# A change to a kernel

A Trainium2 kernel in raw Bass. Each change is traced through the code before it is run; then its result is given, and at the end why.

## The inputs

The reference program's inputs, by name, type and shape:

~~~text
x: float32 [2, 1024, 512]
ctx_1024: float32 [2, 2048, 512]
g_xattn: float32 [1]
g_ffn: float32 [1]
L0_xattn_cos: float32 [2048, 32]
L0_xattn_sin: float32 [2048, 32]
L0_xattn_ln_lat_g: float32 [512]
L0_xattn_ln_lat_b: float32 [512]
L0_xattn_ln_ctx_g: float32 [512]
L0_xattn_ln_ctx_b: float32 [512]
L0_xattn_Wq: float32 [512, 1024]
L0_xattn_Wkv: float32 [512, 2048]
L0_xattn_Wo: float32 [1024, 512]
L0_xattn_bo: float32 [512]
L0_ffn_rhs: float32 [512, 512]
~~~

## The kernel

This version passes the check below. Parts that the changes do not touch are left out, as marked.

~~~python
from contextlib import ExitStack
import concourse.bass as bass
from concourse import mybir
F32 = mybir.dt.float32
F32R = mybir.dt.float32r
BF16 = mybir.dt.bfloat16
ALU = mybir.AluOpType
ACT = mybir.ActivationFunctionType
AX = mybir.AxisListType
P = 128
BATCH = 2
NQ = 1024
NS = 2048
DIM = 512
HEADS = 16
DHEAD = 64
HALF = DHEAD // 2
INNER = HEADS * DHEAD
KT = DIM // P
CH = 512
CT = CH // P
QCH = BATCH * NQ // CH
CCH = BATCH * NS // CH
QUADS = HEADS // 4
PAIRS = HEADS // 2
ALLPAIRS = BATCH * PAIRS
STEPS = NS // P
OT = INNER // P
EPS = 1e-5
SCALE = DHEAD**-0.5
CLIP_LOW = 1.670170079024566e-05
CLIP_HIGH = 59874.14171519782
INT8_MAX = 127.0
ROUND = 12582912.0
def flamingo_kernel(
    nc: bass.Bass,
    x: bass.AP,
    context: bass.AP,
    g_xattn: bass.AP,
    g_ffn: bass.AP,
    cos_t: bass.AP,
    sin_t: bass.AP,
    affines: bass.AP,
    wq: bass.AP,
    wkv: bass.AP,
    wo: bass.AP,
    bo: bass.AP,
    rhs_t: bass.AP,
    out: bass.AP,
):
    q_scr = nc.dram_tensor("q_scr", (BATCH, INNER, 2, NQ), F32, kind="Internal").ap()
    k_scr = nc.dram_tensor("k_scr", (BATCH, QUADS, 4, 4, HALF, NS), F32, kind="Internal").ap()
    v_scr = nc.dram_tensor("v_scr", (BATCH * NS, INNER), F32, kind="Internal").ap()
    sum_scr = nc.dram_tensor("sum_scr", (ALLPAIRS, 2, NQ), F32, kind="Internal").ap()
    rec_scr = nc.dram_tensor("rec_scr", (ALLPAIRS, 2, NQ), F32, kind="Internal").ap()
    o_scr = nc.dram_tensor("o_scr", (BATCH, INNER, NQ), F32, kind="Internal").ap()
    with ExitStack() as ctx:
        sb, _, sem = tools(nc, ctx)
        ident = sb("ident", [P, P])
        ident_bf = sb("ident_bf", [P, P], BF16)
        ones = sb("ones", [P, P])
        eps_col = sb("eps_col", [P, 1])
        gates = sb("gates", [P, 2])
        gate_tanh = sb("gate_tanh", [P, 2])
        with ExitStack() as early:
            esb, _, _ = tools(nc, early)
            w_stage = esb("w_stage", [P, 2, 2048])
            raw = esb("raw", [P, 2, CT, DIM])
            tok = esb("tok", [P, KT, CH])
        k_st = [sb("k_st0", [P, 2, NS], F32R)]
        q_st = [sb("q_st0", [P, 2, 2, NQ], F32R)]
        v_st = [sb("v_st0", [P, STEPS, P])]
        kqv_in = [sem(f"kqv_in{i}") for i in range(2)]
        v_stored = [sem(f"v_stored{i}") for i in range(CT)]
        def load_pair(sp, slot, b, quad, j, pair):
            for a in range(2):
                sp.dma_start(k_st[slot][:, a, :].bitcast(F32), k_scr[b, quad, j + a, :, :, :]).then_inc(kqv_in[slot], 16)
                for twice in range(2):
                    sp.dma_start(q_st[slot][twice * DHEAD:(twice + 1) * DHEAD, a, :, :].bitcast(F32),
                                 q_scr[b, bass.ds(pair * P + a * DHEAD, DHEAD), :, :]).then_inc(kqv_in[slot], 16)
            sp.dma_start(v_st[slot][:, :, :],
                         v_scr[bass.ds(b * NS, NS), bass.ds(pair * P, P)].rearrange("(t p) d -> p t d", p=P)
                         ).then_inc(kqv_in[slot], 16)
        with ExitStack() as stage:
            projections(nc, stage, x, context, cos_t, sin_t, affines, wq, wkv, q_scr, k_scr, v_scr,
                        ident, ident_bf, ones, eps_col, g_xattn, g_ffn, gates, gate_tanh, w_stage, raw, tok, load_pair,
                        v_stored)
        with ExitStack() as scratch:
            ssb, _, _ = tools(nc, scratch)
            rhs_raw = ssb("rhs_raw", [P, KT, DIM])
            rhs_int = ssb("rhs_int", [P, KT, DIM], BF16)
            diag = ssb("diag", [P, KT, P])
            bo_row = ssb("bo_row", [P, DIM])
        late = Late(sb, sem)
        ends = PairEnds(late, sum_scr, rec_scr, o_scr)
        with ExitStack() as stage:
            attention(nc, stage, load_pair, k_st, q_st, v_st, kqv_in, v_stored, late, ends, gate_tanh, wo, bo, rhs_t,
                      rhs_raw, rhs_int, diag, bo_row, o_scr, ident, ident_bf, ones)
        with ExitStack() as stage:
            output(nc, stage, x, o_scr, out, late, ends, gate_tanh, ident_bf, eps_col)
class Late:
    def __init__(self, sb, sem):
        self.o_in = sb("o_in", [P, 2, OT, P])
        self.o_hi = sb("o_hi", [P, 2, OT, P], F32R)
        self.wo_hi = sb("wo_hi", [P, OT, DIM], F32R)
        self.wo_lo = sb("wo_lo", [P, OT, DIM], F32R)
        self.rhs_qt = sb("rhs_qt", [P, KT, DIM], BF16)
        self.scale_row = sb("scale_row", [P, DIM])
        self.bo_gated = sb("bo_gated", [P, DIM])
        self.o_raw = sb("o_raw", [P, NQ])
        self.o_out = sb("o_out", [P, NQ])
        self.recip = sb("recip", [P, NQ])
        self.sum_row = sb("sum_row", [P, NQ])
        self.sum_sq = sb("sum_sq", [P, 2, NQ // P])
        self.rec_sq = sb("rec_sq", [P, 2, NQ // P])
        self.o_loaded = [sem(f"o_loaded{i}") for i in range(2)]
        self.o_hi_made = sem("o_hi_made3")
        self.sum_copied = sem("sum_copied")
        self.sum_stored = sem("sum_stored")
        self.sum_in = sem("sum_in")
        self.rec_made = sem("rec_made")
        self.rec_stored = sem("rec_stored")
        self.rec_in = sem("rec_in")
        self.o_copied = sem("o_copied")
        self.o_made = sem("o_made")
        self.o_stored = sem("o_stored")
class PairEnds:
    def __init__(self, late, sum_scr, rec_scr, o_scr):
        self.late, self.sum_scr, self.rec_scr, self.o_scr = late, sum_scr, rec_scr, o_scr
    def store_sums(self, sp, n):
        late = self.late
        sp.wait_ge(late.sum_copied, n + 1)
        sp.dma_start(self.sum_scr[n], late.sum_row[0:P:DHEAD, :]).then_inc(late.sum_stored, 16)
    def load_sums(self, sp, n):
        late = self.late
        sp.wait_ge(late.sum_stored, 16 * (n + 1))
        sp.dma_start(late.sum_sq[:, :, :], self.sum_scr[n].rearrange("a (p j) -> p a j", p=P)
                     ).then_inc(late.sum_in, 16)
    def store_reciprocals(self, sp, n):
        late = self.late
        sp.wait_ge(late.rec_made, n + 1)
        sp.dma_start(self.rec_scr[n].rearrange("a (p j) -> p a j", p=P), late.rec_sq[:, :, :]
                     ).then_inc(late.rec_stored, 16)
    def load_reciprocals(self, sp, n):
        late = self.late
        sp.wait_ge(late.rec_stored, 16 * (n + 1))
        for a in range(2):
            sp.dma_start(late.recip[a * DHEAD:(a + 1) * DHEAD, :],
                         self.rec_scr[n, a:a + 1, :].broadcast_to((DHEAD, NQ))).then_inc(late.rec_in, 16)
    def fetch_reciprocals(self, sp, n):
        for step in (self.store_sums, self.load_sums, self.store_reciprocals, self.load_reciprocals):
            step(sp, n)
    def store_output(self, sp, n, b, pair):
        late = self.late
        sp.wait_ge(late.o_made, 2 * (n + 1))
        sp.dma_start(self.o_scr[b, bass.ds(pair * P, P), :], late.o_out[:, :]).then_inc(late.o_stored, 16)
    def reciprocals(self, dve, n):
        late = self.late
        dve.wait_ge(late.sum_in, 16 * (n + 1))
        if not isinstance(n, int) or n >= 1:
            dve.wait_ge(late.rec_stored, 16 * n)
        dve.reciprocal(late.rec_sq[:, :, :], late.sum_sq[:, :, :]).then_inc(late.rec_made, 1)
    def normalise(self, eng, n, half):
        late = self.late
        cols = slice(half * NQ // 2, (half + 1) * NQ // 2)
        if half == 0:
            eng.wait_ge(late.rec_in, 32 * (n + 1))
            eng.wait_ge(late.o_copied, n + 1)
            if not isinstance(n, int) or n >= 1:
                eng.wait_ge(late.o_stored, 16 * n)
        eng.tensor_tensor(late.o_out[:, cols], late.o_raw[:, cols], late.recip[:, cols], ALU.mult
                          ).then_inc(late.o_made, 1)
def tools(nc, ctx):
    def sb(name, shape, dt=F32):
        return ctx.enter_context(nc.sbuf_tensor(name, shape, dt))
    def ps(name, shape, dt=F32):
        return ctx.enter_context(nc.psum_tensor(name, shape, dt))
    def sem(name):
        return ctx.enter_context(nc.semaphore(name))
    return sb, ps, sem
def split_product(pe, acc, stationary, moving, waits=((), (), ())):
    terms = [(s, m) for a, b in ((0, 0), (1, 0), (0, 1))
             for s, m in zip(stationary[a], moving[b], strict=True)]
    for n, (s, m) in enumerate(terms):
        if n % KT == 0:
            for sem, value in waits[n // KT]:
                pe.wait_ge(sem, value)
        last = pe.matmul(acc, s, m, start=(n == 0), stop=(n == len(terms) - 1))
    return last
def projections(nc, ctx, x, context, cos_t, sin_t, affines, wq, wkv, q_scr, k_scr, v_scr,
                ident, ident_bf, ones, eps_col, g_xattn, g_ffn, gates, gate_tanh, w_stage, raw, tok, load_pair,
                v_stored):
    sb, ps, sem = tools(nc, ctx)
    WST = 2
    gains = sb("gains", [P, 4, KT])
    moments = sb("moments", [P, CT, 6])
    spacer = sb("spacer", [P, 1])
    warm = sb("warm", [P, 2])
    meanvar = sb("meanvar", [P, CT, 2])
    std = sb("std", [P, CT])
    rstd = sb("rstd", [P, CT])
    tok_hi = sb("tok_hi", [P, 2, KT, CH], F32R)
    tok_lo = sb("tok_lo", [P, 2, KT, CH], F32R)
    wkv_hi = sb("wkv_hi", [P, KT, 2 * INNER], F32R)
    QSLOT = 4
# ... lines 206 to 219 left out
    rope = sb("rope", [P, 2, 2, CH])
    proj_ps = ps("proj_ps", [P, 4, CH])
    turn_ps = ps("turn_ps", [P, KT, CH])
    consts_set = sem("consts_set")
    ident_set = sem("ident_set")
# ... lines 225 to 243 left out
    FRONT_TILES = 1
    CHUNK = (slice(0, CT), moments_made, meanvar_made, std_made, rstd_made, normed)
    FRONT = (slice(0, FRONT_TILES), front_moments_made, front_meanvar_made, front_std_made, front_rstd_made, front_normed)
    BACK = (slice(FRONT_TILES, CT),) + CHUNK[1:]
# ... lines 248 to 264 left out
    MT = INNER // P
    IN_TURN = [(what, j) for j in range(QUADS) for what in "kv"]
    K_AHEAD = IN_TURN[:5] + [("k", 3), ("v", 2), ("v", 3)]
    def banks(what, j, order):
        first_bank = 2 if what == "k" else 0
        acc = turn_ps if order is K_AHEAD and j == 3 else proj_ps
        return acc[:, first_bank:first_bank + 2, :]
    def last_pass(n):
        return 2 * n + 1 if isinstance(n, int) and n < QCH else n + QCH
    def passes(n):
        return (2 * n, 2 * n + 1) if n < QCH else (n + QCH,)
    def slot_read(eng, n):
        if isinstance(n, int) and n < 2:
            return
        if isinstance(n, int) and n < QCH + 2:
            eng.wait_ge(q_summed, MT * (n - 1))
        else:
            eng.wait_ge(k_summed, QUADS * (n - QCH - 1))
    block = ctx.enter_context(nc.Block())
    @block.sync
    def _(sp):
        def load_chunk(n, slot, src):
            if not isinstance(n, int) or n >= 2:
                sp.wait_ge(turned, KT * (n - 1))
            sp.dma_start(raw[:, slot, :, :], src.rearrange("(t p) d -> p t d", p=P)).then_inc(raw_in[slot], 16)
        def load_rope(c, slot, s0):
            if not isinstance(c, int) or c >= 2:
                sp.wait_ge(k_rotated, 2 * QUADS * (c - 1))
            for f, table in enumerate((cos_t, sin_t)):
                for j in range(4):
                    sp.dma_start(rope[j * HALF:(j + 1) * HALF, slot, f, :],
                                 table[:, bass.ds(s0, CH)]).then_inc(rope_in[slot], 16)
        def load_stage(w):
            s = w % WST
# ... lines 299 to 313 left out
        def store_q(n, m):
            g = MT * n + m
            s = g % QSLOT
            b, c0 = n * CH // NQ, n * CH % NQ
            for part, made, t in ((0, q_hi_made, q_hi), (1, q_lo_made, q_lo)):
                sp.wait_ge(made, g + 1)
                sp.dma_start(q_scr[b, m * P:(m + 1) * P, part, c0:c0 + CH],
                             t[:, s, :].bitcast(F32)).then_inc(q_stored[s], 16)
        def chunk_rows(n):
            return x[n * CH:(n + 1) * CH, :] if n < QCH else context[(n - QCH) * CH:(n - QCH + 1) * CH, :]
# ... lines 324 to 342 left out
        def store_v(c, t, tok0):
            sp.wait_ge(v_copied, CT * c + t + 1)
            sp.dma_start(v_scr[bass.ds(tok0 + t * P, P), :], v_out[:, t, :]).then_inc(v_stored[t], 16)
        def store_k(c, quad, b, s0, part):
            s = quad % 2
            made, t = ((k_hi_made, k_hi), (k_lo_made, k_lo))[part]
            sp.wait_ge(made, QUADS * c + quad + 1)
            for half in range(2):
                sp.dma_start(k_scr[b, quad, :, 2 * part + half, :, bass.ds(s0, CH)],
                             t[:, s, half, :].bitcast(F32)).then_inc(k_stored[s], 16)
        def context_chunk(c, slot, ahead, order=IN_TURN):
            b, s0, tok0 = sp.snap(c // 4), sp.snap((c % 4) * CH), sp.snap(c * CH)
            for what, j in order:
# ... lines 356 to 364 left out
                if j == 2 and ahead:
                    load_chunk(c + QCH + 2, slot, context[bass.ds(tok0 + 2 * CH, CH), :])
            if ahead:
                load_rope(c + 2, slot, sp.snap(((c + 2) % 4) * CH))
# ... lines 369 to 387 left out
    def _(pool):
        pool.memset(ident[:, :], 0.0).then_inc(consts_set, 1)
        pool.memset(ident_bf[:, :], 0.0).then_inc(consts_set, 1)
        pool.memset(ones[:, :], 1.0).then_inc(consts_set, 1)
        pool.memset(eps_col[:, :], EPS).then_inc(consts_set, 1)
        pool.wait_ge(consts_set, 4)
        for m in (ident, ident_bf):
            pool.affine_select(out=m[:, :], in_=m[:, :], compare_op=ALU.not_equal, fill=1.0, base=0,
                               pattern=[[-1, P]], channel_multiplier=1).then_inc(ident_set, 1)
        def split_wkv(w):
            pool.wait_ge(w_hi_made, w + 1)
            k = w - 2
            pool.tensor_tensor(wkv_lo[:, k, :], w_stage[:, w % WST, :], wkv_hi[:, k, :].bitcast(F32),
                               ALU.subtract).then_inc(wkv_lo_made, 1)
        for w in range(2):
            pool.wait_ge(w_hi_made, w + 1)
            pool.tensor_tensor(wq_lo[:, 2 * w:2 * w + 2, :], w_stage[:, w, :],
                               wq_hi[:, 2 * w:2 * w + 2, :].bitcast(F32), ALU.subtract).then_inc(w_lo_made, 1)
        for w in range(2, 6):
            split_wkv(w)
    @block.scalar
    def _(act):
        def split_weight(w):
            s = w % WST
            act.wait_ge(stage_in[s], 32 * (w // WST + 1))
            dst = wq_hi[:, 2 * w:2 * w + 2, :] if w < 2 else wkv_hi[:, w - 2, :]
            act.activation(dst, w_stage[:, s, :], ACT.Copy).then_inc(w_hi_made, 1)
        def sqrt(p, part=CHUNK):
            tiles, _, meanvar_made, std_made, _, _ = part
            act.wait_ge(meanvar_made, p + 1)
            act.activation(std[:, tiles], meanvar[:, tiles, 1], ACT.Sqrt, bias=eps_col[:, 0:1]).then_inc(std_made, 1)
        def affine(n):
            which = 0 if isinstance(n, int) and n < QCH else 2
            if not isinstance(n, int) or n >= 1:
                act.wait_ge(tok_lo_made, n)
            for k in range(KT):
                act.wait_ge(turned, KT * n + k + 1)
                act.activation(tok[:, k, :], turn_ps[:, k, :], ACT.Identity, bias=gains[:, which + 1, k:k + 1],
                               scale=gains[:, which, k:k + 1]).then_inc(affine_made, 1)
        act.dma_start(gates[:, 0:1], g_xattn.broadcast_to((P, 1))).then_inc(gates_in, 16)
        act.dma_start(gates[:, 1:2], g_ffn.broadcast_to((P, 1))).then_inc(gates_in, 16)
# ... lines 429 to 457 left out
        def context_chunk(c, slot, ahead, order=IN_TURN):
# ... lines 459 to 478 left out
        with act.Fori(0, CCH // 2 - 1) as i:
            for slot in (1, 0):
                context_chunk(2 * i + 2 - slot, slot, True)
        act.activation(warm[:, 1:2], eps_col[:, :], ACT.Exp)
        context_chunk(CCH - 1, 1, False, K_AHEAD)
    @block.vector
    def _(dve):
        def measure(n, slot, p, again, part=CHUNK):
            tiles, moments_made, meanvar_made, _, _, normed = part
            if again:
                dve.wait_ge(normed, p)
            elif part is FRONT:
                dve.wait_ge(front_in, 16)
            else:
# ... lines 493 to 501 left out
        def chunk_turn(n):
            return n // 2 + 1
        def normalise(slot, p, part=CHUNK):
            tiles, _, _, std_made, rstd_made, normed = part
            dve.wait_ge(std_made, p + 1)
            dve.reciprocal(rstd[:, tiles], std[:, tiles]).then_inc(rstd_made, 1)
            dve.wait_ge(rstd_made, p + 1)
            for t in range(CT)[tiles]:
                last = dve.tensor_scalar(raw[:, slot, t, :], raw[:, slot, t, :], meanvar[:, t, 0:1],
                                         rstd[:, t:t + 1], ALU.subtract, ALU.mult)
            last.then_inc(normed, 1)
        def tok_split(n, slot):
            slot_read(dve, n)
            for half in range(2):
                rows = slice(half * KT // 2, (half + 1) * KT // 2)
                dve.wait_ge(affine_made, KT * n + rows.stop)
                last = dve.tensor_copy(tok_hi[:, slot, rows, :], tok[:, rows, :])
            last.then_inc(tok_hi_made, 1)
            dve.wait_ge(tok_hi_made, n + 1)
            dve.tensor_tensor(tok_lo[:, slot, :, :], tok[:, :, :], tok_hi[:, slot, :, :].bitcast(F32),
                              ALU.subtract).then_inc(tok_lo_made, 1)
# ... lines 523 to 566 left out
                dve.wait_ge(k_rotated, 2 * g + 2)
                if not (isinstance(c, int) and c == 0 and j < 2):
                    dve.wait_ge(k_stored[s], 32 * (g - s))
                dve.tensor_copy(k_hi[:, s, :, :], k_rot[:, s, :, :]).then_inc(k_hi_made, 1)
                dve.wait_ge(k_hi_made, g + 1)
                dve.tensor_tensor(k_lo[:, s, :, :], k_rot[:, s, :, :], k_hi[:, s, :, :].bitcast(F32),
                                  ALU.subtract).then_inc(k_lo_made, 1)
                if j == 0 and ahead:
                    normalise(1 - slot, p)
                if j == 1 and ahead:
                    tok_split(c + QCH + 1, 1 - slot)
        context_chunk(0, 0, True)
        with dve.Fori(0, CCH // 2 - 1) as i:
            for slot in (1, 0):
                context_chunk(2 * i + 2 - slot, slot, True)
        context_chunk(CCH - 1, 1, False)
    @block.tensor
    def _(pe):
        def turn(n, slot):
            parted = isinstance(n, int) and n == 0
            if parted:
                pe.wait_ge(front_normed, 2)
                for k in range(KT):
                    for t in range(FRONT_TILES):
                        pe.transpose(turn_ps[:, k, t * P:(t + 1) * P], raw[:, slot, t, k * P:(k + 1) * P], ident[:, :])
            pe.wait_ge(normed, last_pass(n) + 1)
            for k in range(KT):
                if not isinstance(n, int) or n >= 1:
                    pe.wait_ge(affine_made, KT * (n - 1) + k + 1)
                for t in range(FRONT_TILES if parted else 0, CT):
                    last = pe.transpose(turn_ps[:, k, t * P:(t + 1) * P], raw[:, slot, t, k * P:(k + 1) * P],
                                        ident[:, :])
                last.then_inc(turned, 1)
        pe.wait_ge(ident_set, 2)
        turn(0, 0)
        pe.wait_ge(w_hi_made, 2)
        for n in range(QCH):
            slot = n % 2
            for m in range(MT):
                g = MT * n + m
                if g >= 4:
                    pe.wait_ge(q_lo_made, g - 3)
                last = split_product(
                    pe, proj_ps[:, g % 4, :],
                    [[w[:, k, m * P:(m + 1) * P] for k in range(KT)] for w in (wq_hi, wq_lo)],
                    [[t[:, slot, k, :] for k in range(KT)] for t in (tok_hi, tok_lo)],
                    [[(tok_hi_made, n + 1)], [(w_lo_made, 2)], [(tok_lo_made, n + 1)]])
                last.then_inc(q_summed, 1)
                if m == (4 if n == 0 else 3):
                    turn(n + 1, 1 - slot)
        pe.wait_ge(w_hi_made, 6)
        pe.wait_ge(wkv_lo_made, 4)
        def context_chunk(c, slot, ahead, order=IN_TURN):
            for what, j in order:
                if what == "k":
                    if order is K_AHEAD and j == 3:
                        pe.wait_ge(affine_made, KT * (QCH + CCH))
                    elif not (isinstance(c, int) and c == 0 and j == 0):
                        pe.wait_ge(k_copied, QUADS * c + j)
                    for half in range(2):
                        if isinstance(c, int) and c == 0 and j == 0:
                            pe.wait_ge(q_lo_made, QCH * MT - 1 + half)
                        cols = (2 * j + half) * P
                        last = split_product(
                            pe, banks(what, j, order)[:, half, :],
                            [[w[:, k, cols:cols + P] for k in range(KT)] for w in (wkv_hi, wkv_lo)],
                            [[t[:, slot, k, :] for k in range(KT)] for t in (tok_hi, tok_lo)],
                            [[(tok_hi_made, c + QCH + 1)], [], [(tok_lo_made, c + QCH + 1)]])
                    last.then_inc(k_summed, 1)
                    continue
                if not (isinstance(c, int) and c == 0 and j == 0) and not (order is K_AHEAD and j == 3):
                    pe.wait_ge(v_copied, CT * c + j)
                for half in range(2):
                    cols = INNER + half * CH
                    last = split_product(
                        pe, banks(what, j, order)[:, half, :],
                        [[t[:, slot, k, j * P:(j + 1) * P] for k in range(KT)] for t in (tok_hi, tok_lo)],
                        [[w[:, k, cols:cols + CH] for k in range(KT)] for w in (wkv_hi, wkv_lo)])
                last.then_inc(v_summed, 1)
                if j == 1 and ahead:
                    turn(c + QCH + 1, 1 - slot)
        context_chunk(0, 0, True)
        with pe.Fori(0, CCH // 2 - 1) as i:
            for slot in (1, 0):
                context_chunk(2 * i + 2 - slot, slot, True)
        context_chunk(CCH - 1, 1, False, K_AHEAD)
def attention(nc, ctx, load_pair, k_st, q_st, v_st, kqv_in, v_stored, late, ends, gate_tanh, wo, bo, rhs_t,
              rhs_raw, rhs_int, diag, bo_row, o_scr, ident, ident_bf, ones):
    sb, ps, sem = tools(nc, ctx)
    PSLOT = 4
    k_st.append(sb("k_st1", [P, 2, NS], F32R))
    q_st.append(sb("q_st1", [P, 2, 2, NQ], F32R))
    v_st.append(sb("v_st1", [P, STEPS, P]))
    prob = sb("prob", [P, PSLOT, 2, NQ])
    prob_sum = sb("prob_sum", [P, 2, 2, NQ])
    wo_raw = sb("wo_raw", [P, 2, DIM])
    rhs_amax = sb("rhs_amax", [P, KT])
    rhs_scale = sb("rhs_scale", [P, KT])
    rhs_inv = sb("rhs_inv", [P, KT])
    score_ps = ps("score_ps", [P, 2, NQ])
    value_ps = ps("value_ps", [P, NQ])
    sum_ps = ps("sum_ps", [P, NQ])
    rhs_ps = sum_ps[:, :].bitcast(BF16).rearrange("p (k t c) -> p k t c", k=KT, t=KT)
    row_ps = sum_ps[:, 0:DIM]
    scored = sem("scored")
    exped = sem("exped")
    clipped = sem("clipped")
    added = sem("added")
    valued = sem("valued")
    summed = sem("summed")
    bo_in = sem("bo_in")
    wo_in = sem("wo_in")
    wo_hi_made = sem("wo_hi_made")
    wo_lo_made = sem("wo_lo_made")
    rhs_in = sem("rhs_in")
    rhs_step = sem("rhs_step")
    diag_made = sem("diag_made")
    rhs_turned = sem("rhs_turned")
    rhs_copied = sem("rhs_copied")
    row_made = sem("row_made")
    row_copied = sem("row_copied")
    KQV = 16 * 7
    WO_PIECES = OT // 2
    WO_STEPS = (3, 9, 11, 13)
    def first(n, k=1):
        return isinstance(n, int) and n < k
    def all_pairs(eng, body):
        body(0, 0)
        body(1, 1)
        with eng.Fori(1, ALLPAIRS // 2 - 1) as i:
            for slot in range(2):
                body(2 * i + slot, slot)
        body(ALLPAIRS - 2, 0)
        body(ALLPAIRS - 1, 1)
    block = ctx.enter_context(nc.Block())
    @block.sync
    def _(sp):
        def load(n, slot, b, pair):
            quad, j = sp.snap(pair // 2), sp.snap((pair % 2) * 2)
            if not first(n, 2):
                sp.wait_ge(valued, STEPS * (n - 1))
            load_pair(sp, slot, b, quad, j, pair)
        for s in range(CT):
            sp.wait_ge(v_stored[s], 16 * CCH)
        sp.dma_start(bo_row[:, :], bo.broadcast_to((P, DIM))).then_inc(bo_in, 16)
        sp.dma_start(rhs_raw[:, :, :], rhs_t.rearrange("(t p) k -> p t k", p=P)).then_inc(rhs_in, 16)
        for w in range(WO_PIECES):
            if w == 1:
                load(1, 1, 0, 1)
            if w:
                sp.wait_ge(wo_lo_made, w)
            sp.dma_start(wo_raw[:, :, :],
                         wo[2 * w * P:(2 * w + 2) * P, :].rearrange("(t p) n -> p t n", p=P)).then_inc(wo_in, 16)
        for n in range(2):
            load(n + 2, n, 0, n + 2)
            ends.fetch_reciprocals(sp, n)
            ends.store_output(sp, n, 0, n)
        with sp.Fori(1, ALLPAIRS // 2 - 1) as i:
            for slot in range(2):
                n = 2 * i + slot
                load(n + 2, slot, sp.snap((n + 2) // PAIRS), sp.snap((n + 2) % PAIRS))
                ends.fetch_reciprocals(sp, n)
                ends.store_output(sp, n, sp.snap(n // PAIRS), sp.snap(n % PAIRS))
        sp.wait_ge(late.o_stored, 16 * (ALLPAIRS - 2))
        for t in range(2):
            sp.dma_start(late.o_in[:, t, :, :],
                         o_scr[0, :, t * P:(t + 1) * P].rearrange("(k p) n -> p k n", p=P)).then_inc(late.o_loaded[t], 16)
        ends.fetch_reciprocals(sp, ALLPAIRS - 2)
        ends.store_output(sp, ALLPAIRS - 2, BATCH - 1, PAIRS - 2)
    @block.tensor
    def _(pe):
        def scores(n, slot, s):
            if s == 0:
                pe.wait_ge(kqv_in[slot], KQV * (n // 2 + 1))
            for a in range(2):
                g = 2 * (STEPS * n + s) + a
                if not (first(n) and s == 0):
                    pe.wait_ge(exped, g - 1)
                for half in range(2):
                    cols = slice(half * 512, (half + 1) * 512)
                    for part in range(2):
                        last = pe.matmul(score_ps[:, a, cols], k_st[slot][:, a, s * P:(s + 1) * P],
                                         q_st[slot][:, a, part, cols], start=(part == 0), stop=(part == 1))
                last.then_inc(scored, 1)
        def values(n, slot, s):
            g = STEPS * n + s
            pe.wait_ge(clipped, g + 1)
            if s == 0 and not first(n):
                pe.wait_ge(late.o_copied, n)
            for half in range(2):
                cols = slice(half * 512, (half + 1) * 512)
                for a in range(2):
                    rows = slice(a * DHEAD, (a + 1) * DHEAD)
                    last = pe.matmul(value_ps[rows, cols], v_st[slot][:, s, rows], prob[:, s % PSLOT, a, cols],
                                     start=(s == 0), stop=(s == STEPS - 1))
            last.then_inc(valued, 1)
        def sums(n, slot):
            pe.wait_ge(added, (STEPS - 1) * (n + 1))
            if not first(n):
                pe.wait_ge(late.sum_copied, n)
                pe.wait_ge(row_copied, 1)
            for half in range(2):
                cols = slice(half * 512, (half + 1) * 512)
                for a in range(2):
                    last = pe.matmul(sum_ps[a * DHEAD:(a + 1) * DHEAD, cols], ones[:, 0:DHEAD],
                                     prob_sum[:, slot, a, cols], start=True, stop=True)
            last.then_inc(summed, 1)
        def pair(n, slot):
            scores(n, slot, 0)
            if not first(n):
                values(n - 1, 1 - slot, STEPS - 1)
            for s in range(1, STEPS):
                scores(n, slot, s)
                values(n, slot, s - 1)
                if s == 2 and not first(n):
                    sums(n - 1, 1 - slot)
                if isinstance(n, int) and n == 1 and s == 9:
                    pe.wait_ge(rhs_step, KT + 2 + 3 * KT)
                    pe.wait_ge(late.sum_copied, 1)
                    for k in range(KT):
                        for t in range(KT):
                            last = pe.transpose(rhs_ps[:, k, t, :], rhs_int[:, t, k * P:(k + 1) * P], ident_bf[:, :])
                    last.then_inc(rhs_turned, 1)
                if isinstance(n, int) and n == 1 and s == 12:
                    pe.wait_ge(diag_made, KT)
                    pe.wait_ge(rhs_copied, 1)
                    for t in range(KT):
                        last = pe.matmul(row_ps[:, t * P:(t + 1) * P], ones[:, :], diag[:, t, :], start=True, stop=True)
                    last.then_inc(row_made, 1)
        all_pairs(pe, pair)
        values(ALLPAIRS - 1, 1, STEPS - 1)
        sums(ALLPAIRS - 1, 1)
    @block.scalar
    def _(act):
        def exps(n, s):
            for a in range(2):
                g = STEPS * n + s
                act.wait_ge(scored, 2 * g + a + 1)
                if not (first(n) and s < PSLOT):
                    act.wait_ge(valued, g - PSLOT + 1)
                    behind = max(s - PSLOT, 1) if s >= PSLOT else s - PSLOT + 1
                    act.wait_ge(added, (STEPS - 1) * n + behind)
                act.activation(prob[:, s % PSLOT, a, :], score_ps[:, a, :], ACT.Exp, scale=SCALE).then_inc(exped, 1)
        def copy_values(n):
            act.wait_ge(valued, STEPS * (n + 1))
            if not first(n):
                act.wait_ge(late.o_made, 2 * n)
            act.activation(late.o_raw[:, :], value_ps[:, :], ACT.Copy).then_inc(late.o_copied, 1)
        def copy_sums(n):
            act.wait_ge(summed, n + 1)
            if not first(n):
                act.wait_ge(late.sum_stored, 16 * n)
            act.activation(late.sum_row[:, :], sum_ps[:, :], ACT.Copy).then_inc(late.sum_copied, 1)
        def pair(n, slot):
            exps(n, 0)
            if not first(n):
                copy_values(n - 1)
            for s in range(1, STEPS):
                exps(n, s)
                if s == 3 and not first(n):
                    copy_sums(n - 1)
                if isinstance(n, int) and n == 0 and s in WO_STEPS:
                    w = WO_STEPS.index(s)
                    act.wait_ge(wo_in, 16 * (w + 1))
                    act.activation(late.wo_hi[:, 2 * w:2 * w + 2, :], wo_raw[:, :, :], ACT.Copy).then_inc(wo_hi_made, 1)
                if isinstance(n, int) and n == 0 and s == 14:
                    act.wait_ge(rhs_step, KT + 1)
                    for t in range(KT):
                        act.activation(diag[:, t, :], ident[:, :], ACT.Copy, scale=rhs_scale[:, t:t + 1]).then_inc(diag_made, 1)
                if isinstance(n, int) and n == 1 and s == 11:
                    act.wait_ge(rhs_turned, 1)
                    act.activation(late.rhs_qt[:, :, :], rhs_ps, ACT.Copy).then_inc(rhs_copied, 1)
                if isinstance(n, int) and n == 1 and s == 14:
                    act.wait_ge(row_made, 1)
                    act.activation(late.scale_row[:, :], row_ps, ACT.Copy).then_inc(row_copied, 1)
        all_pairs(act, pair)
        act.wait_ge(late.o_loaded[0], 16)
        act.activation(late.o_hi[:, 0, :, :], late.o_in[:, 0, :, :], ACT.Copy).then_inc(late.o_hi_made, 1)
        copy_values(ALLPAIRS - 1)
        copy_sums(ALLPAIRS - 1)
    @block.vector
    def _(dve):
        def quantise_rhs(k):
            if k in (3, 5, 7, 9):
                t = (k - 3) // 2
                if t == 0:
                    dve.wait_ge(rhs_in, 16)
                dve.tensor_reduce(rhs_amax[:, t:t + 1], rhs_raw[:, t, :], AX.X, ALU.max,
                                  apply_absolute_value=True).then_inc(rhs_step, 1)
            if k == 11:
                dve.wait_ge(rhs_step, KT)
                dve.tensor_scalar(rhs_scale[:, :], rhs_amax[:, :], 1e-12, 1.0 / INT8_MAX, ALU.max,
                                  ALU.mult).then_inc(rhs_step, 1)
                dve.wait_ge(rhs_step, KT + 1)
                dve.reciprocal(rhs_inv[:, :], rhs_scale[:, :]).then_inc(rhs_step, 1)
            if k in range(12, 12 + 3 * KT):
                op, t = divmod(k - 12, KT)
                row = rhs_raw[:, t, :]
                dve.wait_ge(rhs_step, KT + 2 if op == 0 else KT + 3 + (op - 1) * KT + t)
                if op == 0:
                    made = dve.tensor_scalar(row, row, rhs_inv[:, t:t + 1], ROUND, ALU.mult, ALU.add)
                elif op == 1:
                    made = dve.tensor_scalar(row, row, ROUND + INT8_MAX, ROUND - INT8_MAX, ALU.min, ALU.max)
                else:
                    made = dve.tensor_scalar(rhs_int[:, t, :], row, ROUND, None, ALU.subtract)
                made.then_inc(rhs_step, 1)
        def add_probs(n, slot, s):
            dve.wait_ge(clipped, STEPS * n + s + 1)
            total = prob_sum[:, slot, :, :]
            if s == 1:
                if not first(n, 2):
                    dve.wait_ge(summed, n - 1)
                dve.tensor_tensor(total, prob[:, 0, :, :], prob[:, 1, :, :], ALU.add).then_inc(added, 1)
            else:
                dve.wait_ge(added, (STEPS - 1) * n + s - 1)
                dve.tensor_tensor(total, total, prob[:, s % PSLOT, :, :], ALU.add).then_inc(added, 1)
        def pair(n, slot):
            for s in range(STEPS):
                tile = prob[:, s % PSLOT, :, :]
                dve.wait_ge(exped, 2 * (STEPS * n + s) + 2)
                dve.tensor_scalar(tile, tile, CLIP_LOW, CLIP_HIGH, ALU.max, ALU.min).then_inc(clipped, 1)
                behind = 0 if isinstance(n, int) and n == ALLPAIRS - 1 else 1
                if s == 0 and not first(n):
                    add_probs(n - 1, 1 - slot, STEPS - 1)
                if s >= 1 + behind:
                    add_probs(n, slot, s - behind)
                if s == 6 and not first(n):
                    ends.reciprocals(dve, n - 1)
                if s in (10, 13) and not first(n):
                    ends.normalise(dve, n - 1, s // 13)
                if first(n, 2):
                    quantise_rhs(STEPS * n + s)
        all_pairs(dve, pair)
    @block.gpsimd
    def _(pool):
        pool.wait_ge(bo_in, 16)
        pool.tensor_scalar(late.bo_gated[:, :], bo_row[:, :], gate_tanh[:, 0:1], None, ALU.mult)
        for w in range(WO_PIECES):
            rows = slice(2 * w, 2 * w + 2)
            pool.wait_ge(wo_hi_made, w + 1)
            pool.tensor_tensor(late.wo_lo[:, rows, :], wo_raw[:, :, :], late.wo_hi[:, rows, :].bitcast(F32),
                               ALU.subtract).then_inc(wo_lo_made, 1)
def output(nc, ctx, x, o_scr, out, late, ends, gate_tanh, ident_bf, eps_col):
    sb, ps, sem = tools(nc, ctx)
    TILES = BATCH * NQ // P
    TPB = NQ // P
    DEPTH = 5
    PEELED = TPB
    LAST = ALLPAIRS - 1
# ... lines 916 to 936 left out
    last_res = sb("last_res", [P, DIM])
    wo_ps = ps("wo_ps", [P, 2, DIM])
    turn_ps = ps("turn3_ps", [P, 2, 2 * KT, P], BF16)
    ffn_ps = ps("ffn_ps", [P, 2, DIM])
    x_loaded = [sem(f"x_loaded{i}") for i in range(2)]
    o_lo_made = sem("o_lo_made3")
# ... lines 943 to 946 left out
    CHAIN = 8
# ... lines 948 to 956 left out
    def first(t, k=1):
        return isinstance(t, int) and t < k
    def is_last(t):
        return isinstance(t, int) and t == TILES - 1
    def there(t):
        return not isinstance(t, int) or 0 <= t < TILES
    def all_turns(eng, turn):
        for t in range(PEELED):
            turn(t, [(t - k) % 2 for k in range(DEPTH + 1)])
        with eng.Fori(PEELED // 2, TILES // 2) as i:
            for j in range(2):
                turn(2 * i + j, [(j - k) % 2 for k in range(DEPTH + 1)])
        for t in range(TILES, TILES + DEPTH):
            turn(t, [(t - k) % 2 for k in range(DEPTH + 1)])
    def mid_slot(eng, t):
        return t % 4 if isinstance(t, int) else eng.snap(t % 4)
    block = ctx.enter_context(nc.Block())
    @block.sync
    def _(sp):
        def load_x(t, s, row):
            if not first(t, 2):
                sp.wait_ge(biased, t - 1)
            sp.dma_start(x_in[:, s, :], x[bass.ds(row, P), :]).then_inc(x_loaded[s], 16)
        def turn(t, slots):
            b, col, row = sp.snap(t // TPB), sp.snap((t % TPB) * P), sp.snap((t - 1) * P)
            s = slots[0]
            if there(t) and not first(t, 2):
                sp.wait_ge(o_lo_made, t - 1)
                sp.dma_start(late.o_in[:, s, :, :],
                             o_scr[b, :, bass.ds(col, P)].rearrange("(k p) n -> p k n", p=P)
                             ).then_inc(late.o_loaded[s], 16)
            if there(t - 1):
                load_x(t - 1, slots[1], row)
            if isinstance(t, int) and t in (1, 2, 4, 5):
                {1: ends.store_sums, 2: ends.load_sums, 4: ends.store_reciprocals,
                 5: ends.load_reciprocals}[t](sp, LAST)
            if isinstance(t, int) and t == TPB - 1:
                ends.store_output(sp, LAST, BATCH - 1, PAIRS - 1)
                sp.wait_ge(late.o_stored, 16 * ALLPAIRS)
        all_turns(sp, turn)
        for s in range(2):
            sp.wait_ge(res_stored[s], 16 * TILES // 2)
    @block.tensor
    def _(pe):
        def turn(t, slots):
            terms = []
            if there(t - 1):
                s = slots[1]
                pe.wait_ge(late.o_hi_made, t)
                if not first(t - 1, 2):
                    pe.wait_ge(mid_made, t - 2)
                terms = [(o[:, s, k, :], w[:, k, :]) for o, w in
                         ((late.o_hi, late.wo_hi), (late.o_hi, late.wo_lo), (o_lo, late.wo_hi)) for k in range(OT)]
            def attend(part):
                for n in part:
                    last = pe.matmul(wo_ps[:, slots[1], :], *terms[n], start=(n == 0), stop=(n == 3 * OT - 1))
                return last
            if terms:
                attend(range(0, 2 * OT))
            if there(t - 3):
                s = slots[3]
                pe.wait_ge(int_made, t - 2)
                if not first(t - 3, 2):
                    pe.wait_ge(qt_copied, t - 4)
                for k in range(KT):
                    last = pe.transpose(turn_ps[:, s, k, :], y_int[:, s, k * P:(k + 1) * P], ident_bf[:, :])
                last.then_inc(int_turned, 1)
            if terms:
                pe.wait_ge(o_lo_made, t)
                attend(range(2 * OT, 3 * OT)).then_inc(attended, 1)
            if there(t - 3):
                pe.wait_ge(qt_copied, t - 2)
                if not first(t - 3, 2):
                    pe.wait_ge(z_made, t - 4)
                for k in range(KT):
                    last = pe.matmul(ffn_ps[:, s, :], y_qt[:, s, k, :], late.rhs_qt[:, k, :],
                                     start=(k == 0), stop=(k == KT - 1))
                last.then_inc(multiplied, 1)
        all_turns(pe, turn)
    @block.scalar
    def _(act):
        def turn(t, slots):
            if there(t) and not first(t):
                s = slots[0]
                act.wait_ge(late.o_loaded[s], 16 * (t // 2 + 1))
                if not first(t, 2):
                    act.wait_ge(attended, t - 1)
                act.activation(late.o_hi[:, s, :, :], late.o_in[:, s, :, :], ACT.Copy).then_inc(late.o_hi_made, 1)
            if there(t - 2):
                s = slots[2]
                act.wait_ge(meanvar_made, t - 1)
                act.activation(std[:, s, :], meanvar[:, s, 1:2], ACT.Sqrt, bias=eps_col[:, 0:1]).then_inc(std_made, 1)
            if there(t - 3):
                s = slots[3]
                act.wait_ge(int_turned, t - 2)
                if not first(t - 3, 2):
                    act.wait_ge(multiplied, t - 4)
                act.activation(y_qt[:, s, :, :], turn_ps[:, s, 0:KT, :], ACT.Copy).then_inc(qt_copied, 1)
            if there(t - 5):
                s = slots[5]
                row = act.snap((t - 5) * P)
                act.wait_ge(res_made, t - 4)
                act.dma_start(out[bass.ds(row, P), :], last_res[:, :] if is_last(t - 5) else res[:, s, :]
                              ).then_inc(res_stored[s], 16)
        act.activation(warm[:, :], eps_col[:, :], ACT.Sqrt)
        all_turns(act, turn)
    @block.vector
    def _(dve):
        def measure(t, slots):
            s, s4 = slots[2], mid_slot(dve, t - 2)
            dve.wait_ge(attended, t - 1)
            dve.wait_ge(biased, t - 1)
            if not first(t - 2, 4):
                dve.wait_ge(res_made, t - 5)
            dve.scalar_tensor_tensor(out=x_mid[:, s4, :], in0=wo_ps[:, s, :], scalar=gate_tanh[:, 0:1],
                                     in1=x_bias[:, s, :], op0=ALU.mult, op1=ALU.add).then_inc(mid_made, 1)
            dve.wait_ge(late.o_loaded[0], 16)
            dve.wait_ge(mid_made, t - 1)
            dve.bn_stats(moments[:, :], x_mid[:, s4, :]).then_inc(chain, 1)
            dve.wait_ge(chain, CHAIN * (t - 2) + 1)
            dve.memset(spacer[:, :], 0.0)
            dve.bn_aggr(meanvar[:, s, :], moments[:, :]).then_inc(meanvar_made, 1)
        def finish(t, slots):
            s, s4 = slots[4], mid_slot(dve, t - 4)
            dve.wait_ge(multiplied, t - 3)
            if not first(t - 4, 2):
                dve.wait_ge(res_made, t - 5)
            dve.scalar_tensor_tensor(out=z[:, s, :], in0=ffn_ps[:, s, :], scalar=lgate[:, s4, :],
                                     in1=late.scale_row[:, :], op0=ALU.mult, op1=ALU.mult).then_inc(z_made, 1)
        def quantise(t, slots):
            s, s4 = slots[2], mid_slot(dve, t - 2)
            base = CHAIN * (t - 2)
            dve.wait_ge(std_made, t - 1)
            dve.reciprocal(rstd[:, :], std[:, s, :]).then_inc(chain, 1)
            dve.wait_ge(chain, base + 2)
            dve.tensor_scalar(y[:, :], x_mid[:, s4, :], meanvar[:, s, 0:1], rstd[:, 0:1],
                              ALU.subtract, ALU.mult).then_inc(chain, 1)
            dve.wait_ge(chain, base + 3)
            dve.tensor_reduce(amax[:, :], y[:, :], AX.X, ALU.max, apply_absolute_value=True).then_inc(chain, 1)
            dve.wait_ge(chain, base + 4)
            dve.tensor_scalar(lscale[:, :], amax[:, :], 1e-12, 1.0 / INT8_MAX, ALU.max, ALU.mult).then_inc(chain, 1)
            dve.wait_ge(chain, base + 5)
            dve.tensor_scalar(lgate[:, s4, :], lscale[:, :], gate_tanh[:, 1:2], None, ALU.mult)
            dve.reciprocal(linv[:, :], lscale[:, :]).then_inc(chain, 1)
            dve.wait_ge(chain, base + 6)
            dve.tensor_scalar(y_round[:, :], y[:, :], linv[:, 0:1], ROUND, ALU.mult, ALU.add).then_inc(chain, 1)
            dve.wait_ge(chain, base + 7)
            dve.tensor_scalar(y_clip[:, :], y_round[:, :], ROUND + INT8_MAX, ROUND - INT8_MAX,
                              ALU.min, ALU.max).then_inc(chain, 1)
            dve.wait_ge(chain, base + 8)
            if not first(t - 2, 2):
                dve.wait_ge(int_turned, t - 3)
            dve.tensor_scalar(y_int[:, s, :], y_clip[:, :], ROUND, None, ALU.subtract).then_inc(int_made, 1)
        def turn(t, slots):
            if there(t - 2):
                measure(t, slots)
            if isinstance(t, int) and t == 3:
                ends.reciprocals(dve, LAST)
            ending = isinstance(t, int) and t == TILES + 1
            if there(t - 4) and not ending:
                finish(t, slots)
            if there(t - 2):
                quantise(t, slots)
            if ending:
                finish(t, slots)
        all_turns(dve, turn)
    @block.gpsimd
    def _(pool):
        def turn(t, slots):
            if there(t):
                s = slots[0]
                pool.wait_ge(late.o_hi_made, t + 1)
                pool.tensor_tensor(o_lo[:, s, :, :], late.o_in[:, s, :, :], late.o_hi[:, s, :, :].bitcast(F32),
                                   ALU.subtract).then_inc(o_lo_made, 1)
            if there(t - 1):
                s = slots[1]
                pool.wait_ge(x_loaded[s], 16 * ((t - 1) // 2 + 1))
                if not first(t - 1, 2):
                    pool.wait_ge(mid_made, t - 2)
                pool.tensor_tensor(x_bias[:, s, :], x_in[:, s, :], late.bo_gated[:, :], ALU.add).then_inc(biased, 1)
            if there(t - 4):
                s, s4 = slots[4], mid_slot(pool, t - 4)
                pool.wait_ge(z_made, t - 3)
                if not first(t - 4, 2) and not is_last(t - 4):
                    pool.wait_ge(res_stored[s], 16 * ((t - 4) // 2))
                pool.tensor_tensor(last_res[:, :] if is_last(t - 4) else res[:, s, :], z[:, s, :], x_mid[:, s4, :],
                                   ALU.add).then_inc(res_made, 1)
            if isinstance(t, int) and t == 5:
                for half in range(2):
                    ends.normalise(pool, LAST, half)
        all_turns(pool, turn)
def kernel(x, ctx_1024, g_xattn, g_ffn, L0_xattn_cos, L0_xattn_sin, L0_xattn_ln_lat_g, L0_xattn_ln_lat_b,
# ... lines 1149 to 1157 left out
    arrays = {
        "x_dram": np.asarray(x).reshape(BATCH * NQ, DIM),
        "context_dram": np.asarray(ctx_1024).reshape(BATCH * NS, DIM),
        "g_xattn_dram": np.asarray(g_xattn).reshape(1, 1),
# ... lines 1162 to 1173 left out
    args = [nc.dram_tensor(name, a.shape, mybir.dt.from_np(a.dtype), kind="ExternalInput").ap()
            for name, a in arrays.items()]
    result = nc.dram_tensor("out_dram", (BATCH * NQ, DIM), F32, kind="ExternalOutput").ap()
    flamingo_kernel(nc, *args, result)
    ran = run_bass_kernel_spmd(nc, [arrays], core_ids=[0])
    return ran.results[0]["out_dram"].reshape(BATCH, NQ, DIM)
~~~

## The check

Each version is built for the chip and then run in the instruction-level simulator with its race detector on. The run must end, and the outputs must be finite and agree with the reference within bounds. A version can fail by a data race, a semaphore race, a deadlock, NaN or inf, wrong values, a read of memory that it has not written, or a refusal by the build. The simulator fills memory that was never written with NaN and refuses most reads of bytes that still belong to an earlier tile.

## Change 1, to the kernel above

~~~diff
--- before.py
+++ after.py
@@ -68,16 +68,17 @@
             raw = esb("raw", [P, 2, CT, DIM])
             tok = esb("tok", [P, KT, CH])
         k_st = [sb("k_st0", [P, 2, NS], F32R)]
-        q_st = [sb("q_st0", [P, 2, 2, NQ], F32R)]
+        q_st = [sb("q_st0", [P, 2, NQ], F32R)]
         v_st = [sb("v_st0", [P, STEPS, P])]
         kqv_in = [sem(f"kqv_in{i}") for i in range(2)]
         v_stored = [sem(f"v_stored{i}") for i in range(CT)]
         def load_pair(sp, slot, b, quad, j, pair):
             for a in range(2):
-                sp.dma_start(k_st[slot][:, a, :].bitcast(F32), k_scr[b, quad, j + a, :, :, :]).then_inc(kqv_in[slot], 16)
-                for twice in range(2):
-                    sp.dma_start(q_st[slot][twice * DHEAD:(twice + 1) * DHEAD, a, :, :].bitcast(F32),
-                                 q_scr[b, bass.ds(pair * P + a * DHEAD, DHEAD), :, :]).then_inc(kqv_in[slot], 16)
+                for part in range(2):
+                    sp.dma_start(k_st[slot][a * DHEAD:(a + 1) * DHEAD, part, :].bitcast(F32),
+                                 k_scr[b, quad, j + a, 2 * part:2 * part + 2, :, :]).then_inc(kqv_in[slot], 16)
+            sp.dma_start(q_st[slot][:, :, :].bitcast(F32),
+                         q_scr[b, bass.ds(pair * P, P), :, :]).then_inc(kqv_in[slot], 16)
             sp.dma_start(v_st[slot][:, :, :],
                          v_scr[bass.ds(b * NS, NS), bass.ds(pair * P, P)].rearrange("(t p) d -> p t d", p=P)
                          ).then_inc(kqv_in[slot], 16)
@@ -655,7 +656,7 @@
     sb, ps, sem = tools(nc, ctx)
     PSLOT = 4
     k_st.append(sb("k_st1", [P, 2, NS], F32R))
-    q_st.append(sb("q_st1", [P, 2, 2, NQ], F32R))
+    q_st.append(sb("q_st1", [P, 2, NQ], F32R))
     v_st.append(sb("v_st1", [P, STEPS, P]))
     prob = sb("prob", [P, PSLOT, 2, NQ])
     prob_sum = sb("prob_sum", [P, 2, 2, NQ])
@@ -685,7 +686,8 @@
     rhs_copied = sem("rhs_copied")
     row_made = sem("row_made")
     row_copied = sem("row_copied")
-    KQV = 16 * 7
+    KQV = 16 * 6
+    TERMS = ((0, 0), (1, 0), (0, 1))
     WO_PIECES = OT // 2
     WO_STEPS = (3, 9, 11, 13)
     def first(n, k=1):
@@ -738,15 +740,16 @@
         def scores(n, slot, s):
             if s == 0:
                 pe.wait_ge(kqv_in[slot], KQV * (n // 2 + 1))
-            for a in range(2):
-                g = 2 * (STEPS * n + s) + a
+            for half in range(2):
+                g = 2 * (STEPS * n + s) + half
                 if not (first(n) and s == 0):
                     pe.wait_ge(exped, g - 1)
-                for half in range(2):
-                    cols = slice(half * 512, (half + 1) * 512)
-                    for part in range(2):
-                        last = pe.matmul(score_ps[:, a, cols], k_st[slot][:, a, s * P:(s + 1) * P],
-                                         q_st[slot][:, a, part, cols], start=(part == 0), stop=(part == 1))
+                cols = slice(half * 512, (half + 1) * 512)
+                for t, (k_part, q_part) in enumerate(TERMS):
+                    for a in range(2):
+                        rows = slice(a * DHEAD, (a + 1) * DHEAD)
+                        last = pe.matmul(score_ps[:, a, cols], k_st[slot][rows, k_part, s * P:(s + 1) * P],
+                                         q_st[slot][rows, q_part, cols], start=(t == 0), stop=(t == len(TERMS) - 1))
                 last.then_inc(scored, 1)
         def values(n, slot, s):
             g = STEPS * n + s
@@ -799,14 +802,15 @@
     @block.scalar
     def _(act):
         def exps(n, s):
-            for a in range(2):
+            for half in range(2):
                 g = STEPS * n + s
-                act.wait_ge(scored, 2 * g + a + 1)
+                cols = slice(half * 512, (half + 1) * 512)
+                act.wait_ge(scored, 2 * g + half + 1)
                 if not (first(n) and s < PSLOT):
                     act.wait_ge(valued, g - PSLOT + 1)
                     behind = max(s - PSLOT, 1) if s >= PSLOT else s - PSLOT + 1
                     act.wait_ge(added, (STEPS - 1) * n + behind)
-                act.activation(prob[:, s % PSLOT, a, :], score_ps[:, a, :], ACT.Exp, scale=SCALE).then_inc(exped, 1)
+                act.activation(prob[:, s % PSLOT, :, cols], score_ps[:, :, cols], ACT.Exp, scale=SCALE).then_inc(exped, 1)
         def copy_values(n):
             act.wait_ge(valued, STEPS * (n + 1))
             if not first(n):
~~~

### Trace

1. Hunks in diff order.
 - `q_st0` loses a dimension: `[P, 2, 2, NQ]` becomes `[P, 2, NQ]`.
 - `load_pair`: four K transfers, each into 64 partitions of `k_st[slot]`, one Q transfer, and the V transfer as before; all count on `kqv_in[slot]`.
 - `q_st1` takes the same new shape.
 - `KQV` goes from 16 * 7 to 16 * 6, and `TERMS` is new.
 - `scores`: the outer loop is over `half`, with two row groups of 64 and three terms; it touches `score_ps`, `exped` and `scored`.
 - `exps`: one activation per `half` across both heads.

2. Does the semaphore count agree with the transfers? For each pair, `load_pair` issues 2 * 2 K transfers, one Q and one V, which is 6 * 16 = 96. `KQV = 16 * 6` is 96. For n = 0 and 1 the wait is 96, for n = 2 it is 192, and for n = 15 it is 96 * 8 = 768. The old total was 2 * (1 + 2) + 1 = 7, so its constant agreed as well. The count closes, provided that the early call of `load_pair` in the left-out lines is the one load of pair 0.

3. Is the K data in the right place? `store_k` writes `k_scr[b, quad, :, 2 * part + half, :, ...]`, so indices 0 and 1 are the two hi halves and 2 and 3 are the lo halves. The new source `2 * part:2 * part + 2` gives 2 * 32 = 64 rows for head `j + a`, into partitions 64a to 64a+63. Q comes from `pair * P` onward, 128 rows, so head a also lies at 64a, with hi and lo on the second dimension. Indices `[rows, k_part, ...]` and `[rows, q_part, ...]` match. `TERMS` gives hi·hi, lo·hi and hi·lo. Only lo·lo is dropped, a very small product. The values close.

4. Do the two row groups collide in PSUM? `score_ps` is 2 * 1024 fp32, which is four banks. `score_ps[:, a, cols]` is bank 2a + half. For half 0 the two row tiles write banks 0 and 2, for half 1 banks 1 and 3. The Trainium skill (PSUM) says that different row tiles must not access one bank at the same time; here each has its own. Each bank gets one `start` at t == 0, and the interleaved groups lie in different banks, so no `first_mm` clears the other group's bits.

5. Are scores and exps ordered? PE at g waits `exped >= g - 1`. For n = 0, s = 1, half 0, g = 2 and the wait is 1: exp (0, half 0) has read banks 0 and 2. For half 1, g = 3 and the wait is 2. In the last pair, s = 15, half 1, g = 511 and the wait is 510, which covers exp number 509, the same half one step earlier. ACT waits `scored >= 2g + half + 1`, raised on the last matmul (a = 1). The skill's TensorE page says that matmuls complete in program order, so this covers a = 0 too. `prob[:, s % PSLOT, :, cols]` keeps its waits on `valued` and `added`, and DVE still waits for both exps of a step. This place closes.

6. Does the smaller `q_st0` move anything? The order of allocation matters. `with ExitStack() as early` takes `w_stage`, `raw`, `tok` and closes at once. Then `k_st0`, `q_st0`, `v_st0` are taken, on the freed space. Yet `w_stage`, `raw` and `tok` are passed to `projections` and used there. Bytes per partition:
 - `w_stage`: 2 * 2048 * 4 = 16384; `raw`: 2 * 4 * 512 * 4 = 16384; `tok`: 4 * 512 * 4 = 8192. Total 40960.
 - Before: `k_st0` 2 * 2048 * 4 = 16384; `q_st0` 2 * 2 * 1024 * 4 = 16384; `v_st0` 16 * 128 * 4 = 8192. Total 40960, exactly the same.
 - After: `q_st0` is 2 * 1024 * 4 = 8192, so the total is 32768.
 The old staging tensors were thus a cover for the three freed ones, 40 KiB over 40 KiB. Now the cover ends 8 KiB short. Relative to the base, `tok` is at 32768 to 40960, and the next allocation begins at 32768.

7. Who takes those bytes? `projections` first allocates `gains` (64 bytes), `moments` (96), `spacer` (4), `warm` (8), `meanvar` (32), `std` (16), `rstd` (16): 236 bytes, a little more with any padding. Then comes `tok_hi`, 2 * 4 * 512 * 4 = 16384 bytes. So `gains` through `rstd` lie on the start of `tok[:, 0, :]`, and `tok_hi[:, 0]` lies on `tok` shifted by about 240 bytes, or some hundreds if padded. Both sides are live in the same block. This rests on freed space being reused in order, which the exact 40 KiB match points to, as does `scratch` (8 + 4 + 2 + 2 = 16 KiB) under `o_in` and `o_hi` (8 + 8).

8. Does any wait order the overlapping accesses? Take chunk 0. In `affine(0)`, ACT writes `tok[:, k, :]` for k = 0 to 3 with `affine_made` 1 to 4. In `tok_split(0, 0)`, DVE waits `affine_made >= KT * n + rows.stop`, which is 2 for the first half, then `tensor_copy(tok_hi[:, slot, rows, :], tok[:, rows, :])`. It writes `tok_hi[:, 0, 0:2, :]`, about 236 to 8192/2 + 236 in `tok`'s own offsets, so it reaches the first 59 or so columns of `tok[:, 2, :]`. ACT writes `tok[:, 2, :]` after `turned` reaches 3, and nothing orders that with the DVE copy, which waits only for 2. That is two unordered writes to the same SBUF bytes.

9. Is there an earlier one? The first `affine` activation writes `tok[:, 0, :]`, which covers `gains`, and the following activations use `gains[:, which, k:k + 1]` as scale. No wait stands for ACT's own previous write. The Trainium skill's VectorE page reports that a ScalarE accumulator output used as the next op's scale is read stale without a wait, so queue order gives nothing here. `moments` and `meanvar`, written by DVE in `measure` for the next chunk, also lie under `tok[:, 0, :]`; parts of `measure` are left out, so that pair is not decided.

10. Would numbers fail as well? Yes: overwritten `gains`, and a `tok_hi` that replaces `tok` before `tok_lo` reads it, give wrong projections. But the conflicting accesses occur in the first chunk, before any output exists. A read of another tensor's bytes could be refused as such, but these bytes are live and written by their current users.

11. Forecast. The attention changes hold in layout, banks and counts. The shrunken `q_st0` breaks the 40 KiB cover, and `tok` then shares bytes with `gains` and `tok_hi`. Met first, on every schedule, are unordered accesses in the first chunk, so a data race ranks above wrong values and above a refused read.

Verdict before the run: it fails with a data race (chance of passing: 4 in 100).

### Result

The version read memory that it had not written, or went out of bounds.

~~~text
RuntimeError: Attempt to read data for sbuf tensor gains (id: 18) accessed memory that's potentially conflicting with
  - tok (line 176, 
~~~

## Trying a fix

Steps 6, 7 and 9 found this fault: the refused read of `gains`, conflicting with `tok`, is their overlap behind the 32 KiB cover; the message is cut after line 176. The repair must restore the 8 KiB, with later addresses kept in both stages.

~~~diff
--- before.py
+++ after.py
@@ -70,4 +70,5 @@
         k_st = [sb("k_st0", [P, 2, NS], F32R)]
         q_st = [sb("q_st0", [P, 2, NQ], F32R)]
+        sb("q_pad0", [P, 2, NQ])
         v_st = [sb("v_st0", [P, STEPS, P])]
         kqv_in = [sem(f"kqv_in{i}") for i in range(2)]
@@ -658,4 +659,5 @@
     k_st.append(sb("k_st1", [P, 2, NS], F32R))
     q_st.append(sb("q_st1", [P, 2, NQ], F32R))
+    sb("q_pad1", [P, 2, NQ])
     v_st.append(sb("v_st1", [P, STEPS, P]))
     prob = sb("prob", [P, PSLOT, 2, NQ])
~~~

`q_pad0` takes 8192 bytes, so `k_st0` through `v_st0` span 40960 bytes again and `gains` starts behind `tok`. `q_pad1` does the same for `v_st1`, `prob` and what follows, so no stage-two tensor moves onto a first-stage buffer whose store may still be in flight. The space total equals that of the passing kernel. The remaining risk is the new `scores` and `exps`, which the first fault kept from running; their banks and waits close on reading. Chance of passing: 88 in 100.

The patched version passed the check.

The run confirms the two pads together; the patched version was not run on a chip. `q_pad0` cures the fault, moving `gains` and `tok_hi` off `tok` with no added wait. `q_pad1` was not tested alone, and its reason, a first-stage store perhaps still in flight, is a guess at left-out lines. The patch gives up the space that the smaller Q tensors saved. The try's sentence that later addresses must be kept in both stages goes too far. A pad allocated ahead of `gains` on the `projections` stack would also keep `gains` and `tok_hi` off `tok`, and free its bytes afterwards. That layout was not run: `v_st0` would then lie on `raw[:, 1, :, :]` instead of `tok`, and the waits before the early load of pair 0 are in left-out lines.

## Why change 1 failed

The deciding rule, that most reads of bytes belonging to another tile are refused, comes from the check's description and the message. Before the change, equal byte sums protected these lines: the three persistent tensors covered all of the freed staging tensors, so no tensor of `projections` lay on them. No wait did that work. The code shows that a chip would be harmed too, since `tok` values would serve as gains (not run).

The trace in hindsight. Steps 6, 7 and 9 reached the cause. Step 10 went wrong: "A read of another tensor's bytes could be refused as such, but these bytes are live and written by their current users." The stated check refuses most reads of bytes that still belong to an earlier tile, and `tok` is the earlier one; being live is no exemption.

Step 11 then ranked the race first. For the pair of step 8 the printed waits showed otherwise: the DVE copy needs `affine_made` at 2, so two activations have already run, and the second reads `gains` after `tok[:, 0, :]` was written. The unsafe read precedes that copy. Step 8's overlap of `tok_hi` with `tok[:, 2, :]` is sound arithmetic without padding (4096 + 236 bytes, 59 columns), but no run shows that race; the patched version removes it, as the restored cover moves `tok_hi` off `tok`. The counts of steps 2 and 5 hold.

To carry over. When a change shrinks a tensor allocated over freed but still used buffers, sum both sides in bytes. If a later tensor lands on a live one, forecast by the first read of overwritten bytes, since this checker refuses most such reads, before a later unordered pair.
